# A change to a kernel

A Trainium2 kernel in raw Bass. Each change is traced through the code before it is run; then its result is given, and at the end why.

## The inputs

From the reference program:

~~~python
kernel_name = 'mk_perceiver_d4_seqx_r4_d57b8e'
~~~

The reference program's inputs, by name, type and shape:

~~~text
x: float32 [1, 128, 256]
ctx_1024: float32 [1, 12544, 256]
fside_SxS2_0: float32 [128, 12544]
fside_BxS2_0: float32 [1, 12544]
mask_BxS2_ik0: int32 [1, 12544]
mask_Bx1x1xS2_fk0: float32 [1, 1, 1, 12544]
L0_xattn_q_w: float32 [256, 256]
L0_xattn_q_b: float32 [256]
L0_xattn_k_w: float32 [256, 256]
L0_xattn_k_b: float32 [256]
L0_xattn_v_w: float32 [256, 256]
L0_xattn_v_b: float32 [256]
L0_attn_Wq: float32 [256, 256]
L0_attn_bq: float32 [256]
L0_attn_Wk: float32 [256, 256]
L0_attn_bk: float32 [256]
L0_attn_Wv: float32 [256, 256]
L0_attn_bv: float32 [256]
L0_ffn_Wg: float32 [256, 16]
L0_ffn_bg: float32 [16]
L0_ffn_w1: float32 [16, 256, 256]
L0_ffn_b1: float32 [16, 1]
L0_ffn_w2: float32 [16, 256, 256]
L0_ffn_b2: float32 [16, 1]
L0_ffn_w3: float32 [16, 256, 256]
L0_ffn_b3: float32 [16, 1]
L1_xattn_Wk: float32 [256, 256]
L1_xattn_bk: float32 [256]
L1_xattn_Wv: float32 [256, 256]
L1_xattn_bv: float32 [256]
L1_xattn_Wq: float32 [256, 256]
L1_xattn_bq: float32 [256]
L1_xattn_Wo: float32 [256, 256]
L1_xattn_bo: float32 [256]
L1_attn_Wq: float32 [256, 256]
L1_attn_Wk: float32 [256, 256]
L1_attn_Wv: float32 [256, 256]
L1_attn_Wb: float32 [256, 4]
L1_attn_conv_q_w: float32 [256, 4]
L1_attn_conv_k_w: float32 [256, 4]
L1_attn_conv_v_w: float32 [256, 4]
L1_attn_ms_w3: float32 [256, 3]
L1_attn_ms_w15: float32 [256, 15]
L1_attn_ms_w31: float32 [256, 31]
L1_attn_kernel_mix_w: float32 [192, 64]
L1_attn_channel_mixer_w: float32 [256, 256]
L1_attn_fusion_w1: float32 [268, 512]
L1_attn_fusion_b1: float32 [512]
L1_attn_fusion_w2: float32 [512, 12]
L1_attn_fusion_b2: float32 [12]
L1_attn_o_norm_w: float32 [64]
L1_attn_Wo: float32 [256, 256]
L1_ffn_gate_w: float32 [256, 8]
L1_ffn_w1: float32 [8, 256, 512]
L1_ffn_b1: float32 [8, 512]
L1_ffn_ln1_g: float32 [8, 512]
L1_ffn_ln1_b: float32 [8, 512]
L1_ffn_w2: float32 [8, 512, 256]
L1_ffn_b2: float32 [8, 256]
L1_ffn_ln_g: float32 [256]
L1_ffn_ln_b: float32 [256]
L2_xattn_wq: float32 [256, 256]
L2_xattn_bq: float32 [256]
L2_xattn_wk: float32 [256, 256]
L2_xattn_bk: float32 [256]
L2_xattn_wv: float32 [256, 256]
L2_xattn_bv: float32 [256]
L2_xattn_wo: float32 [256, 256]
L2_xattn_bo: float32 [256]
L2_attn_W: float32 [256, 768]
L2_ffn_w1: float32 [256, 1024]
L2_ffn_b1: float32 [1024]
L2_ffn_w2: float32 [1024, 256]
L2_ffn_b2: float32 [256]
L3_xattn_Wq: float32 [256, 256]
L3_xattn_bq: float32 [256]
L3_xattn_Wk: float32 [256, 256]
L3_xattn_bk: float32 [256]
L3_xattn_Wv: float32 [256, 256]
L3_xattn_bv: float32 [256]
L3_xattn_Wo: float32 [256, 256]
L3_xattn_bo: float32 [256]
L3_attn_ln_w: float32 [256]
L3_attn_ln_b: float32 [256]
L3_attn_w_qkv: float32 [768, 256]
L3_attn_w_out: float32 [256, 256]
L3_ffn_centroids: float32 [8, 256]
L3_ffn_ln_g: float32 [8, 256]
L3_ffn_ln_b: float32 [8, 256]
L3_ffn_w1: float32 [8, 1024, 256]
L3_ffn_b1: float32 [8, 1024]
L3_ffn_w2: float32 [8, 256, 1024]
L3_ffn_b2: float32 [8, 256]
~~~

## The kernel

This version passes the check below. Parts that the changes do not touch are left out, as marked.

~~~python
from contextlib import ExitStack
import numpy as np
import concourse.bass as bass
from concourse import mybir
F32 = mybir.dt.float32
I32 = mybir.dt.int32
F32R = mybir.dt.float32r
ALU = mybir.AluOpType
ACT = mybir.ActivationFunctionType
AX = mybir.AxisListType.X
P = 128
D = 256
DC = D // P
NKEYS = 12544
# ... lines 15 to 18 left out
class Module:
    def __init__(self, nc, name):
        self.nc, self.name, self.stack, self.sems = nc, name, ExitStack(), {}
    def sb(self, name, shape, dtype=F32):
        return self.stack.enter_context(self.nc.sbuf_tensor(f"{self.name}_{name}", shape, dtype))
    def ps(self, name, shape=(P, 512), dtype=F32):
        return self.stack.enter_context(self.nc.psum_tensor(f"{self.name}_{name}", list(shape), dtype))
    def sem(self, name):
        if name not in self.sems:
            self.sems[name] = self.nc.alloc_semaphore(f"{self.name}_{name}")
        return self.sems[name]
# ... lines 30 to 50 left out
def cross_attention(nc, st, name, w, mask_kind):
    m = Module(nc, name)
    sb, ps, sem = m.sb, m.ps, m.sem
# ... lines 54 to 59 left out
    xnT = sb("xnT", [P, DC, P])
# ... lines 61 to 94 left out
    p_proj, p_oT = ps("p_proj"), ps("p_oT")
    HIGH, LOW = 0, 1
    PRODUCTS = ((HIGH, HIGH), (HIGH, LOW), (LOW, HIGH))
# ... lines 98 to 129 left out
    with nc.Block() as block:
        @block.sync
        def _(e):
            ctx_dram = w["ctxT"].rearrange("(c p) n -> p c n", p=P)
            def load(b, odd):
# ... lines 135 to 142 left out
                if mask_kind:
                    if late:
                        e.wait_ge(sem("mask_made"), b - 1)
                    src = w["mask"]
# ... lines 147 to 219 left out
        def _(e):
# ... lines 221 to 224 left out
            def project(b, odd, part, half=None):
# ... lines 226 to 233 left out
                steps = [(a, c, c == 0 and a == PRODUCTS[0], c == DC - 1 and a == PRODUCTS[-1])
# ... lines 235 to 346 left out
                i.then_inc(sem("out_made"), 1)
        @block.scalar
        def _(e):
            e.wait_ge(sem("stats"), 2)
            e.activation(rstd[:, 0:1], rstd[:, 1:2], ACT.Sqrt).then_inc(sem("root"), 1)
            def copy_proj(b, odd, part):
                nk = keys(b)
                e.wait_ge(sem("projected"), b * 4 + part + 1)
                if part < 2:
                    e.activation(kT[:, odd, HIGH, part, 0:nk], p_proj[:, 0:nk], ACT.Identity,
                                 bias=bias_k[:, part:part + 1]).then_inc(sem("k_high"), 1)
# ... lines 358 to 367 left out
            def body(b, odd):
                first, last = isinstance(b, int) and b == 0, isinstance(b, int) and b == LAST
                nk = keys(b)
                for h in range(HX):
# ... lines 372 to 374 left out
                    e.activation(prob[:, h % P_RING, 0:nk], p_s[h % S_RING][:, 0:nk], ACT.Exp,
                                 bias=neg_max[:, odd, h:h + 1]).then_inc(sem("exped"), 1)
# ... lines 377 to 408 left out
        def _(e):
# ... lines 410 to 423 left out
            def k_low(b, odd, part):
                nk = keys(b)
                e.wait_ge(sem("k_high"), b * 2 + part + 1)
                e.scalar_tensor_tensor(kT[:, odd, LOW, part, 0:nk], p_proj[:, 0:nk], bias_k[:, part:part + 1],
                                       kT[:, odd, HIGH, part, 0:nk].bitcast(F32), ALU.add,
                                       ALU.subtract).then_inc(sem("proj_copied"), 1)
# ... lines 430 to 518 left out
            if has_wo:
# ... lines 520 to 523 left out
                e.wait_ge(sem("out_made"), 1)
# ... lines 525 to 531 left out
NB = NKEYS // KB2
QUADS = 4
SLOTS = 8
WAVES = 16
LAG = 7
RING = 3
# ... lines 538 to 541 left out
PRODUCTS = ((HIGH, HIGH), (HIGH, LOW), (LOW, HIGH))
def cross_attention_turned(nc, st, name, w, mask_kind):
    m = Module(nc, name)
    sb, ps, sem = m.sb, m.ps, m.sem
# ... lines 546 to 552 left out
    xnT = sb("xnT", [P, DC, P])
# ... lines 554 to 559 left out
    ones = sb("ones", [2, P])
# ... lines 561 to 585 left out
    p_proj, p_oT = ps("p_proj"), ps("p_oT")
# ... lines 587 to 606 left out
    with nc.Block() as block:
        @block.sync
        def _(e):
# ... lines 610 to 617 left out
            def stack(b):
                odd = b % 2
                if b >= 2:
                    e.wait_ge(sem("s_made"), s_done(s_at((b - 2) * WAVES + 15, 1)))
# ... lines 622 to 668 left out
        def _(e):
            e.memset(ones[:], 1.0).then_inc(sem("ones_made"), 1)
            e.wait_ge(sem("ones_made"), 1)
            e.tensor_scalar(minus[:], ones[:], -1.0, None, ALU.mult).then_inc(sem("minus_made"), 1)
# ... lines 673 to 676 left out
            else:
                e.nop().then_inc(sem("nat_set"), 1)
# ... lines 679 to 683 left out
            def make_mask():
                e.wait_ge(sem("mask_loaded"), 16)
                if mask_kind == "int":
                    e.tensor_scalar(mask[:], raw[:], 0.0, -BIG, ALU.is_gt, ALU.mult).then_inc(sem("mask_split"), 1)
# ... lines 688 to 692 left out
                e.tensor_tensor(mask_part[:, LOW], mask[:], mask_part[:, HIGH].bitcast(F32), ALU.subtract).then_inc(sem("mask_split"), 1)
            def split_ctx(b):
# ... lines 695 to 700 left out
                e.tensor_tensor(ctx_part[:, odd, LOW], ctx[:], ctx_part[:, odd, HIGH].bitcast(F32),
                                ALU.subtract).then_inc(sem("ctx_split"), 1)
# ... lines 703 to 705 left out
            def take_step(b):
# ... lines 707 to 709 left out
                e.tensor_tensor(step[:], tops[:, b % 2, :, 2], top[:, b % 2], ALU.subtract).then_inc(sem("stepped"), 1)
# ... lines 711 to 728 left out
        def _(e):
            def project(b, i, bank):
                odd = b % 2
                steps = [(a, c, c == 0 and a == PRODUCTS[0], c == DC - 1 and a == PRODUCTS[-1])
                         for a in PRODUCTS for c in range(DC)]
                if i < 4:
                    part, half = i // 2, i % 2
# ... lines 736 to 752 left out
            def maxima(g, r):
                b, j, half = g // WAVES, g // 4 % 4, g % 4 // 2
# ... lines 755 to 764 left out
            def scores(u):
                b, half = u // WAVES, u % 4 // 2
# ... lines 767 to 784 left out
            def values(k):
                q, half = k // 2, k % 2
# ... lines 787 to 817 left out
            e.matmul(s_bank[1][:, 0:D], ones[0:1, :], bias_q[:], start=False, stop=True).then_inc(sem("q_made"), 1)
# ... lines 819 to 850 left out
            if has_wo:
# ... lines 852 to 859 left out
                mm.then_inc(sem("out_made"), 1)
        @block.scalar
        def _(e):
            def evacuate(b, i, bank):
                e.wait_ge(sem("projected"), b * ITEMS + i + 1)
                if i < 4:
                    part, half = i // 2, i % 2
                    if i == 0 and b >= 2:
                        for j in range(QUADS):
                            e.wait_ge(sem(f"k_stacked_{b % 2}_{j}"), b // 2 * 6 * 16)
                    e.activation(kT[:, b % 2, HIGH, part, half * HALF:(half + 1) * HALF], bank[:, 0:HALF], ACT.Identity,
                                 bias=bias_k[:, part:part + 1]).then_inc(sem("k_high"), 1)
                else:
                    tt = v_tiles(i)
                    if i == 4 and b >= 2:
                        e.wait_ge(sem("valued"), 8 * (b - 1))
                    e.activation(v[:, b % 2, tt[0]:tt[0] + len(tt), :, 0:HD],
                                 bank[:, 0:len(tt) * D].rearrange("p (t h d) -> p t h d", t=len(tt), h=HX),
                                 ACT.Copy).then_inc(sem("v_made"), 1)
            def exps(u, r):
                k, half = u // 2, u % 4 // 2
# ... lines 881 to 909 left out
            for i, bank in enumerate([p_proj] + m_bank):
                evacuate(0, i, bank)
# ... lines 912 to 914 left out
            for i, bank in enumerate([s_bank[2], p_oT, s_bank[0], p_proj]):
                evacuate(0, 4 + i, bank)
            for g in range(LAST_G):
# ... lines 918 to 921 left out
                if u % WAVES == 2 and u > 2:
                    copy_out(u // WAVES - 1)
                if g % 2 == 1 and g // WAVES + 1 < NB:
                    evacuate(g // WAVES + 1, g % WAVES // 2, p_proj)
                if g % 4 == 1 and 0 <= g // 4 - 1 < NB * QUADS:
                    copy_q(g // 4 - 1)
                if g % WAVES == 4 and g > 4 and g // WAVES - 1 < NB:
                    rise(g // WAVES - 1)
        @block.vector
        def _(e):
            def k_low(b, i, bank):
                part, keys = i // 2, slice(i % 2 * HALF, (i % 2 + 1) * HALF)
                e.wait_ge(sem("k_high"), 4 * b + i + 1)
                e.scalar_tensor_tensor(kT[:, b % 2, LOW, part, keys], bank[:, 0:HALF], bias_k[:, part:part + 1],
                                       kT[:, b % 2, HIGH, part, keys].bitcast(F32), ALU.add, ALU.subtract).then_inc(sem("k_split"), 1)
# ... lines 937 to 944 left out
            e.tensor_scalar(xn[:], x[:], mean_var[:, 0:1], rstd[:, 1:2], ALU.subtract, ALU.mult).then_inc(sem("normed"), 1)
            e.wait_ge(sem("xn_turned"), 1)
            e.tensor_copy(xnT[:].rearrange("p c n -> p (c n)"), s_bank[0][:, 0:D]).then_inc(sem("xnT_copied"), 1)
            e.wait_ge(sem("k_weights_high"), 1)
            e.tensor_tensor(wk_part[:, LOW], wk, wk_part[:, HIGH].bitcast(F32), ALU.subtract).then_inc(sem("k_weights_split"), 1)
            e.wait_ge(sem("ctx_0_high"), 1)
            e.tensor_tensor(ctx_part[:, 0, LOW], ctx[:], ctx_part[:, 0, HIGH].bitcast(F32), ALU.subtract).then_inc(sem("ctx_0_split"), 1)
            e.wait_ge(sem("v_weights_high"), 1)
            e.tensor_tensor(wv_part[:, LOW], wv, wv_part[:, HIGH].bitcast(F32), ALU.subtract).then_inc(sem("v_weights_split"), 1)
            e.wait_ge(sem("k_bias"), 16)
            for i, bank in enumerate([p_proj] + m_bank):
                k_low(0, i, bank)
# ... lines 957 to 962 left out
            e.scalar_tensor_tensor(heads[:, :, 2 * HD:3 * HD].bitcast(F32R), made, float(HD) ** -0.5, heads[:, :, 0:HD],
                                   ALU.mult, ALU.subtract).then_inc(sem("nat_filled"), 1)
# ... lines 965 to 967 left out
            def top_of(g, r):
                b, half = g // WAVES, g % 4 // 2
                n, h = m_at(g, r), g // 4 % 4 * 4 + g % 2 * 2 + r
                e.wait_ge(sem("m_made"), m_done(n))
                e.tensor_reduce(tops[:, b % 2, h, half:half + 1], m_bank[n % RING][:, 0:HALF], AX,
# ... lines 973 to 984 left out
            def split_top(q):
# ... lines 986 to 994 left out
                e.tensor_tensor(columns(q, LOW).bitcast(F32R), t, columns(q, HIGH), ALU.subtract).then_inc(sem("raised"), 1)
            def accumulate(b):
                n = m_o_at(b)
                e.wait_ge(sem("m_made"), m_done(n))
                e.wait_ge(sem("scaled"), b + 1)
                a = acc[:, :, 0:HD + 1]
                e.tensor_tensor(a, a, m_bank[n % RING][:].rearrange("p (h d) -> p h d", h=HX)[:, :, 0:HD + 1],
                                ALU.add).then_inc(sem("m_free"), 1)
            for g in range(LAST_G):
# ... lines 1004 to 1009 stand in the diff
                    top_of(g, 1)
                if g % 4 == 0 and 0 < g <= WAVE_END:
# ... lines 1012 to 1019 stand in the diff
            for p in range(2):
                e.tensor_tensor(o[:, p * P:(p + 1) * P].rearrange("q (j r d) -> q j r d", j=4, r=2),
                                acc[:].rearrange("q (j p r) d -> q p j r d", j=4, p=2)[:, p, :, :, 0:HD],
                                rsum[:].rearrange("q (j p r) -> q p j r", j=4, p=2)[:, p].unsqueeze(3).broadcast_to([P, 4, 2, HD]),
                                ALU.mult).then_inc(sem("rsum"), 1)
            e.wait_ge(sem("rsum"), 3)
            e.wait_ge(sem("out_weights"), 48 if has_wo else 16)
            e.tensor_tensor(o[:], o[:], bias_v[:], ALU.add).then_inc(sem("o_final"), 1)
            e.wait_ge(sem("o_final"), 1)
            if has_wo:
# ... lines 1030 to 1033 left out
                e.wait_ge(sem("out_made"), 1)
                e.tensor_tensor(x[:], x[:], p_proj[:, 0:D], ALU.add)
# ... lines 1036 to 1040 left out
    def link(i):
        count[0] += 1
        i.then_inc(sem, 1)
        e.wait_ge(sem, count[0])
# ... lines 1045 to 1047 left out
def norm_vector(e, m, link, tag, scratch, src, out, eps=1e-5):
    stats, mean_var, rstd = scratch
    link(e.bn_stats(stats[:], src))
# ... lines 1051 to 1054 left out
    e.tensor_scalar(out, src, mean_var[:, 0:1], rstd[:, 1:2], ALU.subtract, ALU.mult).then_inc(m.sem(f"{tag}_normed"), 1)
# ... lines 1056 to 1059 left out
def turn_chunks(e, ident, bank, src, chunks=DC):
    for c in range(chunks):
        i = e.transpose(bank[:, c * P:(c + 1) * P], src[:, c * P:(c + 1) * P], ident[:])
# ... lines 1063 to 1073 left out
def chunked(w):
    return w.rearrange("(c p) n -> p c n", p=P)
def one_head_attention(nc, st, name, w, kind):
    m = Module(nc, name)
    sb, ps, sem = m.sb, m.ps, m.sem
    x, ident = st["x"], st["ident"]
    columns = kind == "columns"
    scale = float(D) ** -0.5
    scratch = norm_scratch(m, "ln")
    xn, xnT = sb("xn", [P, D]), sb("xnT", [P, DC, P])
# ... lines 1084 to 1090 left out
    p_x, p_q, p_k, p_v, p_s, p_t, p_o = (ps(n) for n in ("p_x", "p_q", "p_k", "p_v", "p_s", "p_t", "p_o"))
    loads = [(wq, chunked(w["wq"])), (wk, chunked(w["wk"])), (wv, chunked(w["wv"])), (mask, w["mask"])]
    if columns:
        loads += [(bq, w["bq"]), (bk, w["bk"]), (bv, w["bv"])]
    with nc.Block() as block:
        @block.sync
        def _(e):
            for t, src in loads:
                e.dma_start(t[:], src).then_inc(sem("weights"), 16)
        @block.tensor
        def _(e):
# ... lines 1102 to 1104 left out
            e.wait_ge(sem("weights"), 16 * len(loads))
            project_turned(e, p_q, wq, xnT)
            project_turned(e, p_k, wk, xnT).then_inc(sem("qk_made"), 1)
            project_rows(e, p_v[:, 0:D], xnT, wv).then_inc(sem("v_made"), 1)
# ... lines 1109 to 1123 left out
            e.matmul(p_o[:, 0:D], probs_by_key[:], v[:], start=True, stop=True).then_inc(sem("out_made"), 1)
        @block.scalar
        def _(e):
            norm_scalar(e, m, "ln", scratch)
            e.wait_ge(sem("qk_made"), 1)
            e.wait_ge(sem("weights"), 16 * len(loads))
            for c in range(DC):
                part = p_k[:, c * P:(c + 1) * P]
                i = e.activation(kT[:, c, :], part, ACT.Identity, bias=bk[:, c:c + 1]) if columns else \
# ... lines 1133 to 1138 left out
            e.activation(prob[:], s[:], ACT.Exp, bias=low[:, 0:1], accum_out=total[:]).then_inc(sem("exped"), 1)
        @block.vector
        def _(e):
# ... lines 1142 to 1144 left out
            e.tensor_copy(xnT[:].rearrange("p c n -> p (c n)"), p_x[:, 0:D]).then_inc(sem("xnT_copied"), 1)
            e.wait_ge(sem("qk_made"), 1)
            e.wait_ge(sem("weights"), 16 * len(loads))
# ... lines 1148 to 1166 left out
            if columns:
                e.tensor_scalar(prob[:], prob[:], inv[:, 0:1], None, ALU.mult).then_inc(sem("prob_scaled"), 1)
                e.wait_ge(sem("out_made"), 1)
                e.tensor_tensor(x[:], x[:], p_o[:, 0:D], ALU.add)
            else:
                e.wait_ge(sem("prob_turned"), 1)
                e.tensor_copy(probT[:], p_t[:, 0:P]).then_inc(sem("probT_copied"), 1)
                e.wait_ge(sem("out_made"), 1)
                e.scalar_tensor_tensor(x[:], p_o[:, 0:D], inv[:, 0:1], x[:], ALU.mult, ALU.add)
    m.end()
def token_choice_experts(nc, st, name, w):
    m = Module(nc, name)
    sb, ps, sem = m.sb, m.ps, m.sem
    x, ident = st["x"], st["ident"]
    E, K, RING = 16, 64, 8
    scratch = norm_scratch(m, "ln")
    xn, xnT = sb("xn", [P, D]), sb("xnT", [P, DC, P])
    wg, bg = sb("wg", [P, DC, E]), sb("bg", [E, 1])
    b12, b3 = sb("b12", [P, 2, E]), sb("b3", [E, 1])
    w1, w2, w3 = (sb(n, [P, RING, DC, D]) for n in ("w1", "w2", "w3"))
    logits = sb("logits", [E, P])
    top, low, total, inv = (sb(n, [E, 1]) for n in ("top", "low", "total", "inv"))
    prob, left, taken, best = sb("prob", [E, P]), sb("left", [E, P]), sb("taken", [E, P]), sb("best", [E, 8])
# ... lines 1190 to 1193 left out
    with nc.Block() as block:
        @block.sync
        def _(e):
            for t, src in ((wg, chunked(w["wg"])), (bg, w["bg"]), (b12, w["b12"]), (b3, w["b3"])):
                e.dma_start(t[:], src).then_inc(sem("gate_weights"), 16)
            for x_ in range(E):
                if x_ >= RING:
                    e.wait_ge(sem("y_made"), x_ - RING + 1)
                for t, src in ((w1, w["w1"]), (w2, w["w2"]), (w3, w["w3"])):
                    e.dma_start(t[:, x_ % RING, :, :], chunked(src[x_])).then_inc(sem(f"expert_loaded_{x_ % RING}"), 16)
        @block.tensor
        def _(e):
# ... lines 1206 to 1212 left out
            def layers(x_, k):
                r = x_ % 2
                if k == 1:
# ... lines 1216 to 1218 left out
                    project_turned(e, p_h1[r], w1[:, x_ % RING], xnT).then_inc(sem("h1_made"), 1)
                if k == 2:
# ... lines 1221 to 1223 left out
                    project_turned(e, p_h2[r], w2[:, x_ % RING], h1[:, r]).then_inc(sem("h2_made"), 1)
# ... lines 1225 to 1241 left out
        def _(e):
            norm_scalar(e, m, "ln", scratch)
            e.wait_ge(sem("low"), 1)
            e.activation(prob[:], logits[:], ACT.Exp, bias=low[:, 0:1], accum_out=total[:]).then_inc(sem("exped"), 1)
            for x_ in range(E):
# ... lines 1247 to 1250 left out
                e.activation(h1[:, x_ % 2].rearrange("p c n -> p (c n)"), p_h1[x_ % 2][:, 0:D], ACT.Relu,
                             bias=b12[:, 0, x_:x_ + 1]).then_inc(sem("h1_done"), 1)
# ... lines 1253 to 1255 left out
                e.activation(h2[:, x_ % 2].rearrange("p c n -> p (c n)"), p_h2[x_ % 2][:, 0:D], ACT.Relu,
                             bias=b12[:, 1, x_:x_ + 1]).then_inc(sem("h2_done"), 1)
        @block.vector
        def _(e):
# ... lines 1260 to 1262 left out
            e.tensor_copy(xnT[:].rearrange("p c n -> p (c n)"), p_w[:, 0:D]).then_inc(sem("xnT_copied"), 1)
# ... lines 1264 to 1271 left out
            for k in range(K // 8):
                src = prob if k == 0 else left
# ... lines 1274 to 1276 left out
            e.tensor_tensor(taken[:], prob[:], left[:], ALU.mult).then_inc(sem("taken"), 1)
# ... lines 1278 to 1287 left out
def top_two_experts(nc, st, name, w):
    m = Module(nc, name)
    sb, ps, sem = m.sb, m.ps, m.sem
    x, ident = st["x"], st["ident"]
    E, H = 8, 512
    HC = H // P
    scratch, scratch2 = norm_scratch(m, "ln"), norm_scratch(m, "out")
    xn, xnT = sb("xn", [P, D]), sb("xnT", [P, DC, P])
    gate = sb("gate", [P, DC, E])
    w1 = sb("w1", [P, E, DC, H])
    w2 = sb("w2", [P, E, HC, D])
    b1 = sb("b1", [1, E, H])
    g1, b1n = sb("g1", [P, E, HC]), sb("b1n", [P, E, HC])
    b2 = sb("b2", [E, D])
    out_g, out_b = sb("out_g", [P, D]), sb("out_b", [P, D])
    ones = sb("ones", [1, P])
    logits, total, inv, low = sb("logits", [P, E]), sb("total", [P, 1]), sb("inv", [P, 1]), sb("low", [P, 1])
    gates, best, wanted = sb("gates", [P, 2 * E]), sb("best", [P, 8]), sb("wanted", [P, 8])
    left, chosen, weight = sb("left", [P, 2 * E]), sb("chosen", [P, E]), sb("weight", [P, E])
# ... lines 1307 to 1312 left out
    p_h, p_t, p_y = ([ps(f"{n}{i}") for i in range(2)] for n in ("p_h", "p_t", "p_y"))
    with nc.Block() as block:
        @block.sync
        def _(e):
            small = ((gate, chunked(w["gate"])), (b1, w["b1"]), (g1, w["g1"]), (b1n, w["b1n"]), (b2, w["b2"]),
                     (out_g, w["out_g"]), (out_b, w["out_b"]))
            for t, src in small:
                e.dma_start(t[:], src).then_inc(sem("small_weights"), 16)
            for x_ in range(E):
                e.dma_start(w1[:, x_], chunked(w["w1"][x_])).then_inc(sem(f"w1_loaded_{x_}"), 16)
            for x_ in range(E):
                e.dma_start(w2[:, x_], chunked(w["w2"][x_])).then_inc(sem(f"w2_loaded_{x_}"), 16)
        @block.gpsimd
        def _(e):
            e.memset(ones[:], 1.0).then_inc(sem("constants"), 1)
# ... lines 1328 to 1332 left out
        def _(e):
# ... lines 1334 to 1337 left out
            project_rows(e, p_g[:, 0:E], xnT, gate).then_inc(sem("gated"), 1)
            e.wait_ge(sem("constants"), 1 + E + 8)
            for x_ in range(E):
                e.wait_ge(sem(f"w1_loaded_{x_}"), 16)
# ... lines 1342 to 1346 left out
                i.then_inc(sem("h_made"), 1)
# ... lines 1348 to 1350 left out
            e.matmul(p_g[:, 0:D], weightT[:], b2[:], start=True, stop=True).then_inc(sem("b2_made"), 1)
            def second(x_):
# ... lines 1353 to 1356 left out
                project_rows(e, p_y[x_ % 2][:, 0:D], a[:, x_ % 2], w2[:, x_], HC).then_inc(sem("y_made"), 1)
# ... lines 1358 to 1366 left out
        def _(e):
            norm_scalar(e, m, "ln", scratch)
            e.wait_ge(sem("low"), 1)
            e.activation(gates[:, 0:E], logits[:], ACT.Exp, bias=low[:, 0:1], accum_out=total[:]).then_inc(sem("exped"), 1)
            for x_ in range(E):
                e.wait_ge(sem("h_made"), x_ + 1)
                e.copy(h[:, x_], p_h[x_ % 2][:]).then_inc(sem("h_copied"), 1)
# ... lines 1374 to 1376 left out
            for x_ in range(E):
# ... lines 1378 to 1380 left out
                for c in range(HC):
                    i = e.activation(a[:, x_ % 2, c, :], p_t[x_ % 2][:, c * P:(c + 1) * P], ACT.Gelu,
                                     bias=b1n[:, x_, c:c + 1], scale=g1[:, x_, c:c + 1])
# ... lines 1384 to 1386 left out
        def _(e):
# ... lines 1388 to 1390 left out
            e.tensor_copy(xnT[:].rearrange("p c n -> p (c n)"), p_x[:, 0:D]).then_inc(sem("xnT_copied"), 1)
# ... lines 1392 to 1420 left out
            for x_ in range(E):
                e.tensor_scalar(h[:, x_], h[:, x_], mean_var[:, x_, 0:1], rstd[:, 1, x_:x_ + 1],
                                ALU.subtract, ALU.mult).then_inc(sem("h_normed"), 1)
# ... lines 1424 to 1439 left out
def delta_rule_attention(nc, st, name, w):
    m = Module(nc, name)
    sb, ps, sem = m.sb, m.ps, m.sem
    x, ident = st["x"], st["ident"]
    NH, HW = 4, 64
    LEVELS = 7
    H2 = 2 * D
    HC = H2 // P
    G = 3 * NH
    scratch = norm_scratch(m, "ln")
    xn, xnT = sb("xn", [P, D]), sb("xnT", [P, DC, P])
# ... lines 1451 to 1495 left out
    def half(h):
        return slice(HW * (h % 2), HW * (h % 2) + HW), h // 2
    with nc.Block() as block:
        @block.sync
        def _(e):
            for n, (t, src) in enumerate(loads):
                e.dma_start(t, src).then_inc(sem("first_weights" if n < first_loads else "weights"), 16)
# ... lines 1503 to 1507 left out
        def _(e):
# ... lines 1509 to 1512 left out
            for i in range(3):
                project_turned(e, bank[1 + i], wqkv[:, i], xnT).then_inc(sem("qkv_made"), 1)
            project_rows(e, bank[0][:, 0:NH], xnT, wb).then_inc(sem("beta_made"), 1)
# ... lines 1516 to 1521 left out
            for n, (src, b) in enumerate(((nat[:, 1], 1), (kb[:], 2), (nat[:, 0], 3))):
                e.wait_ge(sem("rows_ready"), n + 1)
                turn_chunks(e, ident, bank[b], src.rearrange("p a b -> p (a b)")).then_inc(sem("rows_turned"), 1)
# ... lines 1525 to 1548 left out
            e.wait_ge(sem("weights"), ALL)
            e.wait_ge(sem("ms_made"), 1)
            for unit in range(12):
                h, j, scale, chunk, side = unit // 3, unit % 3, unit // 4, unit // 2 % 2, unit % 2
# ... lines 1553 to 1576 left out
            project_rows(e, bank[2][:, 0:D], oT, wo).then_inc(sem("out_made"), 1)
        @block.scalar
        def _(e):
# ... lines 1580 to 1591 left out
            for n, (dst, b) in enumerate(((kT, 1), (kbT, 2), (qT, 3))):
                e.wait_ge(sem("rows_turned"), n + 1)
                e.copy(flat(dst), bank[b][:, 0:D]).then_inc(sem("turned_copied"), 1)
# ... lines 1595 to 1599 left out
            e.wait_ge(sem("weights"), ALL)
# ... lines 1601 to 1608 left out
        def _(e):
# ... lines 1610 to 1612 left out
            e.tensor_copy(flat(xnT), bank[0][:, 0:D]).then_inc(sem("xnT_copied"), 1)
            e.wait_ge(sem("first_weights"), FIRST)
            for i in range(3):
                e.wait_ge(sem("pre_copied"), i + 1)
                for j in range(4):
                    for c in range(DC):
                        src, tap, dst = pre[:, i, c, j:j + P], short[:, i, c, j:j + 1], conv[:, i, c, :]
                        t = e.tensor_scalar(dst, src, tap, None, ALU.mult) if j == 0 else \
                            e.scalar_tensor_tensor(dst, src, tap, dst, ALU.mult, ALU.add)
# ... lines 1622 to 1628 left out
                e.nop().then_inc(sem("convolved"), 1)
# ... lines 1630 to 1643 left out
            e.nop().then_inc(sem("branch_copied"), 1)
# ... lines 1645 to 1648 left out
            e.nop().then_inc(sem("rows_ready"), 1)
# ... lines 1650 to 1653 left out
            e.nop().then_inc(sem("rows_ready"), 1)
            e.wait_ge(sem("weights"), ALL)
            for n, (dst, out) in enumerate(((AT, 2), (locT, 6))):
                e.wait_ge(sem("products"), n + 1)
                for odd in range(2):
                    d = dst[:, odd:NH:2, :]
# ... lines 1660 to 1669 left out
            def convolve(first, last):
                for k in range(first, min(last, len(every_tap))):
                    s, j = every_tap[k]
                    at = LEAD - (TAPS[s] - 1) + j
                    for c in range(DC):
                        src, tap, dst = vpad[:, c, at:at + P], taps[s][:, c, j:j + 1], ms[:, s, c, :]
                        i = e.tensor_scalar(dst, src, tap, None, ALU.mult) if j == 0 else \
                            e.scalar_tensor_tensor(dst, src, tap, dst, ALU.mult, ALU.add)
                        i.then_inc(sem("ms_taps"), 1)
                    e.wait_ge(sem("ms_taps"), 2 * (k + 1))
            def quarter(level):
                link(e.tensor_tensor(BT[:, level % 2], AT[:], below[:, level, :].unsqueeze(1).broadcast_to([P, NH, P]), ALU.mult))
            quarter(0)
            for level in range(LEVELS):
                e.nop().then_inc(sem("B_masked"), 1)
# ... lines 1685 to 1688 left out
                if level + 1 < LEVELS:
                    quarter(level + 1)
# ... lines 1691 to 1693 left out
                link(e.tensor_tensor(flat(X), flat(X), bank[1][:], ALU.subtract))
                link(e.tensor_tensor(flat(XT), flat(XT), bank[0][:], ALU.subtract))
                e.nop().then_inc(sem("X_updated"), 1)
            e.nop().then_inc(sem("ms_made"), 1)
# ... lines 1698 to 1705 left out
            e.nop().then_inc(sem("means_made"), 1)
# ... lines 1707 to 1711 left out
            e.tensor_tensor(lg[:], lg[:], mx[:].unsqueeze(2).broadcast_to([P, NH, 3]), ALU.subtract).then_inc(sem("lg_shifted"), 1)
# ... lines 1713 to 1731 left out
            e.tensor_copy(flat(oT), bank[1][:, 0:D]).then_inc(sem("oT_copied"), 1)
            e.wait_ge(sem("out_made"), 1)
            e.tensor_tensor(x[:], x[:], bank[2][:, 0:D], ALU.add)
    m.end()
STEP = 256.0
MAGIC = 1.5 * 2.0 ** 23
def rounded_ffn(nc, st, name, w):
    m = Module(nc, name)
# ... lines 1740 to 1819 stand in the diff
    sb, ps, sem = m.sb, m.ps, m.sem
    x, ident = st["x"], st["ident"]
    NH, HW = 4, 64
    scratch, scratch2 = norm_scratch(m, "ln"), norm_scratch(m, "ln2")
    xn, xa, xaT = sb("xn", [P, D]), sb("xa", [P, D]), sb("xaT", [P, DC, P])
    ln_w, ln_b = sb("ln_w", [P, D]), sb("ln_b", [P, D])
    wqkv, wo = sb("wqkv", [P, DC, 3 * D]), sb("wo", [P, DC, D])
    cos, sin = sb("cos", [P, HW]), sb("sin", [P, HW])
# ... lines 1828 to 1836 left out
    p_x, p_qk, p_v, p_t, p_o = (ps(n) for n in ("p_x", "p_qk", "p_v", "p_t", "p_o"))
    p_s = [ps(f"p_s{i}") for i in range(2)]
    loads = ((ln_w, w["ln_w"]), (ln_b, w["ln_b"]), (wqkv, chunked(w["wqkv"])), (wo, chunked(w["wo"])),
             (cos, w["cos"]), (sin, w["sin"]), (mask, w["mask"]))
    with nc.Block() as block:
        @block.sync
        def _(e):
            for t, src in loads:
                e.dma_start(t[:], src).then_inc(sem("weights"), 16)
        @block.tensor
        def _(e):
# ... lines 1848 to 1855 left out
            for h in range(NH):
                r = slice(HW * (h % 2), HW * (h % 2) + HW)
# ... lines 1858 to 1866 left out
            for h in range(NH):
                i = e.matmul(p_o[:, h * HW:(h + 1) * HW], probT[:, h, :], v[:, h * HW:(h + 1) * HW], start=True, stop=True)
# ... lines 1869 to 1872 left out
            project_rows(e, p_v[:, 0:D], oT, wo).then_inc(sem("out_made"), 1)
        @block.scalar
        def _(e):
# ... lines 1876 to 1880 left out
            for h in range(NH):
                e.activation(prob[:, h, :], s[:, h, :], ACT.Exp, bias=low[:, h:h + 1],
                             accum_out=total[:, h:h + 1]).then_inc(sem("exped"), 1)
        @block.vector
        def _(e):
# ... lines 1886 to 1890 left out
            e.wait_ge(sem("weights"), 16 * len(loads))
# ... lines 1892 to 1898 left out
            H = HW // 2
            link(e.tensor_tensor(turn[:, :, 0:H], qk[:, :, H:HW], over(sin, 0, H), ALU.mult))
            link(e.tensor_tensor(turn[:, :, H:HW], qk[:, :, 0:H], over(sin, H, HW), ALU.mult))
# ... lines 1902 to 1916 left out
            e.tensor_tensor(o[:], p_o[:, 0:D].rearrange("p (h d) -> p h d", h=NH),
# ... lines 1918 to 1921 left out
            e.wait_ge(sem("out_made"), 1)
            e.tensor_tensor(x[:], x[:], p_v[:, 0:D], ALU.add)
    m.end()
def nearest_expert(nc, st, name, w):
    m = Module(nc, name)
    sb, ps, sem = m.sb, m.ps, m.sem
    x, ident = st["x"], st["ident"]
    E, F, RING = 8, 1024, 4
    FC = F // P
    scratch, scratch2 = norm_scratch(m, "ln"), norm_scratch(m, "ln2")
    xn, xnT, xh, xhT = sb("xn", [P, D]), sb("xnT", [P, DC, P]), sb("xh", [P, D]), sb("xhT", [P, DC, P])
    cent = sb("cent", [P, DC, E])
    g, b = sb("g", [P, E, DC]), sb("b", [P, E, DC])
    b1, b2 = sb("b1", [P, E, FC]), sb("b2", [E, D])
    w1, w2 = sb("w1", [P, RING, DC, F]), sb("w2", [P, RING, FC, D])
    aff, best = sb("aff", [P, 2 * E]), sb("best", [P, 8])
    wanted, left, one = sb("wanted", [P, 8]), sb("left", [P, 2 * E]), sb("one", [P, E])
# ... lines 1939 to 1942 left out
    p_h = [ps(f"p_h{i}", [P, F]) for i in range(2)]
    p_y = [ps(f"p_y{i}") for i in range(2)]
    small = ((cent, chunked(w["cent"])), (g, w["g"]), (b, w["b"]), (b1, w["b1"]), (b2, w["b2"]))
    with nc.Block() as block:
        @block.sync
        def _(e):
            for t, src in small:
                e.dma_start(t[:], src).then_inc(sem("small_weights"), 16)
            for x_ in range(E):
                if x_ >= RING:
                    e.wait_ge(sem("y_made"), x_ - RING + 1)
                e.dma_start(w1[:, x_ % RING], chunked(w["w1"][x_])).then_inc(sem(f"expert_loaded_{x_ % RING}"), 16)
                e.dma_start(w2[:, x_ % RING], chunked(w["w2"][x_])).then_inc(sem(f"expert_loaded_{x_ % RING}"), 16)
        @block.tensor
        def _(e):
# ... lines 1958 to 1961 left out
            project_rows(e, p_g[:, 0:E], xnT, cent).then_inc(sem("aff_made"), 1)
            e.wait_ge(sem("ln2_normed"), 1)
            turn_chunks(e, ident, p_x, xh).then_inc(sem("xh_turned"), 1)
            def first(x_):
# ... lines 1966 to 1970 left out
                project_turned(e, p_h[x_ % 2], w1[:, x_ % RING], xe[:, x_ % 2], FC).then_inc(sem("h_made"), 1)
            def second(x_):
# ... lines 1973 to 1976 left out
                project_rows(e, p_y[x_ % 2][:, 0:D], h[:, x_ % 2], w2[:, x_ % RING], FC).then_inc(sem("y_made"), 1)
            for n in range(E + 1):
                if n < E:
                    first(n)
                if n == 1:
# ... lines 1982 to 1984 left out
                    e.matmul(p_g[:, 0:D], weightT[:], b2[:], start=True, stop=True).then_inc(sem("b2_made"), 1)
# ... lines 1986 to 1994 left out
        def _(e):
# ... lines 1996 to 2000 left out
            for x_ in range(E):
                e.wait_ge(sem("h_made"), x_ + 1)
# ... lines 2003 to 2008 left out
        def _(e):
# ... lines 2010 to 2012 left out
            e.tensor_copy(xnT[:].rearrange("p c n -> p (c n)"), p_x[:, 0:D]).then_inc(sem("xnT_copied"), 1)
# ... lines 2014 to 2017 left out
            def affine(x_):
                if x_ >= 2:
                    e.wait_ge(sem("h_made"), x_ - 1)
# ... lines 2021 to 2048 left out
            for x_ in range(E):
                e.wait_ge(sem("h_made"), x_ + 1)
# ... lines 2051 to 2062 left out
def build(nc, a, modules=None):
# ... lines 2064 to 2097 left out
    def L0_ffn():
        token_choice_experts(nc, st, "L0f", {"wg": a["L0_ffn_Wg"], "bg": a["L0_ffn_bg"], "b12": a["L0_ffn_b12"],
                             "b3": a["L0_ffn_b3"], "w1": a["L0_ffn_w1"], "w2": a["L0_ffn_w2"], "w3": a["L0_ffn_w3"]})
# ... lines 2101 to 2106 left out
    def L1_ffn():
        top_two_experts(nc, st, "L1f", {"gate": a["L1_ffn_gate_w"], "w1": a["L1_ffn_w1"], "b1": a["L1_ffn_b1"],
                        "g1": a["L1_ffn_ln1_g"], "b1n": a["L1_ffn_ln1_b"], "w2": a["L1_ffn_w2"],
                        "b2": a["L1_ffn_b2"], "out_g": a["L1_ffn_ln_g"], "out_b": a["L1_ffn_ln_b"]})
    def L2_ffn():
        rounded_ffn(nc, st, "L2f", {n: a[f"L2_ffn_{n}"] for n in ("w1", "b1", "w2", "b2")})
# ... lines 2113 to 2116 left out
    def L3_ffn():
        nearest_expert(nc, st, "L3f", {"cent": a["L3_ffn_centroids"], "g": a["L3_ffn_ln_g"], "b": a["L3_ffn_ln_b"],
                       "w1": a["L3_ffn_w1"], "b1": a["L3_ffn_b1"], "w2": a["L3_ffn_w2"], "b2": a["L3_ffn_b2"]})
# ... lines 2120 to 2131 left out
def lay_out(inputs):
    a = {n: np.asarray(v) for n, v in inputs.items()}
    col = lambda v: np.ascontiguousarray(v.reshape(-1, P).T)
    row = lambda v: np.ascontiguousarray(np.broadcast_to(v.reshape(1, -1), (P, v.size)))
    T = lambda v: np.ascontiguousarray(np.swapaxes(v, -1, -2))
# ... lines 2137 to 2145 left out
    for n in ("L0_xattn_k_b", "L1_xattn_bk", "L2_xattn_bk", "L3_xattn_bk"):
        out[n] = col(a[n])
# ... lines 2148 to 2160 left out
    for n in ("L0_attn_bq", "L0_attn_bk", "L1_attn_fusion_b1"):
        out[n] = col(a[n])
# ... lines 2163 to 2167 left out
        out[n] = per_expert(a[n])
    channels = lambda v: v.reshape(DC, P, -1).transpose(1, 0, 2)
    out["L1_attn_short"] = np.stack([channels(a[f"L1_attn_conv_{n}_w"]) for n in "qkv"], axis=1)
    for n in (3, 15, 31):
        out[f"L1_attn_ms{n}"] = channels(a[f"L1_attn_ms_w{n}"])
    mix = a["L1_attn_kernel_mix_w"].reshape(3, 64, 64).transpose(1, 0, 2)
    out["L1_attn_mix"] = np.zeros((P, 2, 3, 64), np.float32)
    out["L1_attn_mix"][:64, 0], out["L1_attn_mix"][64:, 1] = mix, mix
# ... lines 2176 to 2182 stand in the diff
    gap = i[:, None] - i[None, :]
    out["c_window"] = np.where((gap >= 0) & (gap < 32), 0.0, -BIG).astype(np.float32)
    out["c_below"] = np.stack([((i[None, :] // (2 * s) == i[:, None] // (2 * s)) & (i[None, :] % (2 * s) >= s)
                                & (i[:, None] % (2 * s) < s)) for s in (1, 2, 4, 8, 16, 32, 64)],
                              axis=1).astype(np.float32)
    inv = (1.0 / 10000.0 ** (np.arange(0, 64, 2, dtype=np.float32) / 64)).astype(np.float32)
    angle = i.astype(np.float32)[:, None] * np.concatenate([inv, inv])[None, :]
    out["c_cos"] = np.cos(angle).astype(np.float32)
# ... lines 2191 to 2205 left out
~~~

## The check

Each version is built for the chip and then run in the instruction-level simulator with its race detector on. The run must end, and the outputs must be finite and agree with the reference within bounds. A version can fail by a data race, a semaphore race, a deadlock, NaN or inf, wrong values, a read of memory that it has not written, or a refusal by the build. The simulator fills memory that was never written with NaN and refuses most reads of bytes that still belong to an earlier tile.

## Change 1, to the kernel above

~~~diff
--- before.py
+++ after.py
@@ -1004,6 +1004,8 @@
                 u = g - LAG
                 if g < WAVE_END:
                     top_of(g, 0)
+                if g % 2 == 0 and g // WAVES + 1 < NB and 0 < g % WAVES <= 8:
+                    k_low(g // WAVES + 1, g % WAVES // 2 - 1, p_proj)
                 if g % 4 == 0 and 0 < g <= WAVE_END:
                     raise_top(g // 4 - 1)
                 if g < WAVE_END:
@@ -1012,8 +1014,6 @@
                     split_top(g // 4 - 1)
                 if u % WAVES == 4 and u > 4:
                     accumulate(u // WAVES - 1)
-                if g % 2 == 0 and g // WAVES + 1 < NB and 0 < g % WAVES <= 8:
-                    k_low(g // WAVES + 1, g % WAVES // 2 - 1, p_proj)
             e.wait_ge(sem("m_free"), m_done(m_o_at(NB - 1)))
             e.reciprocal(rsum[:], acc[:, :, HD]).then_inc(sem("rsum"), 1)
             e.wait_ge(sem("rsum"), 1)
@@ -1740,80 +1740,106 @@
     sb, ps, sem = m.sb, m.ps, m.sem
     x, ident = st["x"], st["ident"]
     F = 1024
-    FC = F // P
+    FC, H = F // P, F // 2
     scratch = norm_scratch(m, "ln")
     xn, xnT = sb("xn", [P, D]), sb("xnT", [P, DC, P])
     w1, w2 = sb("w1", [P, DC, F]), sb("w2", [P, FC, D])
-    b1, b2 = sb("b1", [1, F]), sb("b2", [1, D])
-    ones = sb("ones", [1, P])
-    h, c, left, frac = sb("h", [P, F]), sb("c", [P, F]), sb("left", [P, 2, F]), sb("frac", [P, F])
-    y, flag = sb("y", [P, 2, F]), sb("flag", [P, F])
+    b1, b1_steps, b2 = sb("b1", [P, FC]), sb("b1_steps", [P, FC]), sb("b2", [1, D])
+    steps = sb("steps", [1, P])
+    quarter, warm = sb("quarter", [P, 1]), sb("warm", [P, 1])
+    h, c, away, above = (sb(n, [P, 2, H]) for n in ("h", "c", "away", "above"))
+    piece = sb("piece", [P, 2, H])
+    y = sb("y", [P, 2, 2, H])
     hT = sb("hT", [P, FC, P])
     out = sb("out", [P, D])
     p_x, p_o = ps("p_x"), ps("p_o")
-    p_h = ps("p_h", [P, F])
+    p_h = [ps(f"p_h{i}", [P, 2 * P]) for i in range(4)]
     with nc.Block() as block:
         @block.sync
         def _(e):
-            for t, src in ((w1, chunked(w["w1"])), (w2, chunked(w["w2"])), (b1, w["b1"]), (b2, w["b2"])):
-                e.dma_start(t[:], src).then_inc(sem("weights"), 16)
+            e.dma_start(b1[:], w["b1"]).then_inc(sem("b1_loaded"), 16)
+            for half in range(2):
+                e.dma_start(w1[:, :, half * H:(half + 1) * H],
+                            chunked(w["w1"])[:, :, half * H:(half + 1) * H]).then_inc(sem("w1_loaded"), 16)
+            e.dma_start(w2[:], chunked(w["w2"])).then_inc(sem("w2_loaded"), 16)
+            e.dma_start(b2[:], w["b2"]).then_inc(sem("w2_loaded"), 16)
         @block.gpsimd
         def _(e):
-            e.memset(ones[:], 1.0).then_inc(sem("ones"), 1)
+            e.memset(quarter[:], 0.25).then_inc(sem("quarter"), 1)
+            e.memset(steps[:], STEP).then_inc(sem("steps"), 1)
+            e.wait_ge(sem("b1_loaded"), 16)
+            e.tensor_scalar(b1_steps[:], b1[:], STEP, None, ALU.mult).then_inc(sem("b1_scaled"), 1)
         @block.tensor
         def _(e):
             e.wait_ge(sem("ln_normed"), 1)
             turn_chunks(e, ident, p_x, xn).then_inc(sem("xn_turned"), 1)
             e.wait_ge(sem("xnT_copied"), 1)
-            e.wait_ge(sem("weights"), 64)
-            e.wait_ge(sem("ones"), 1)
-            for fc in range(FC):
-                f = slice(fc * P, (fc + 1) * P)
-                for k in range(DC):
-                    e.matmul(p_h[:, f], w1[:, k, f], xnT[:, k, :], start=k == 0, stop=False)
-                i = e.matmul(p_h[:, f], b1[:, f], ones[:], start=False, stop=True)
-            i.then_inc(sem("h_made"), 1)
-            e.wait_ge(sem("h_done"), 1)
-            for fc in range(FC):
-                e.matmul(p_o[:, 0:D], hT[:, fc, :], w2[:, fc, :], start=fc == 0, stop=False)
-            e.matmul(p_o[:, 0:D], ones[:], b2[:], start=False, stop=True).then_inc(sem("out_made"), 1)
+            for pair in range(4):
+                if pair % 2 == 0:
+                    e.wait_ge(sem("w1_loaded"), 16 * (pair // 2 + 1))
+                for n in range(2):
+                    f = slice((2 * pair + n) * P, (2 * pair + n + 1) * P)
+                    for k in range(DC):
+                        i = e.matmul(p_h[pair][:, n * P:(n + 1) * P], w1[:, k, f], xnT[:, k, :], start=k == 0, stop=k == DC - 1)
+                i.then_inc(sem("h_made"), 1)
+            e.wait_ge(sem("w2_loaded"), 32)
+            for half in range(2):
+                e.wait_ge(sem("h_done"), half + 1)
+                for fc in range(half * 4, half * 4 + 4):
+                    e.matmul(p_o[:, 0:D], hT[:, fc, :], w2[:, fc, :], start=fc == 0, stop=False)
+            e.wait_ge(sem("steps"), 1)
+            e.matmul(p_o[:, 0:D], steps[:], b2[:], start=False, stop=True).then_inc(sem("out_made"), 1)
         @block.scalar
         def _(e):
             norm_scalar(e, m, "ln", scratch)
-            for k in range(2):
-                e.wait_ge(sem("piece_ends"), k + 1)
-                e.activation(y[:, k, :], left[:, k, :], ACT.Gelu).then_inc(sem("gelus"), 1)
+            e.wait_ge(sem("quarter"), 1)
+            e.activation(warm[:], quarter[:], ACT.Gelu).then_inc(sem("warmed"), 1)
+            e.wait_ge(sem("b1_scaled"), 1)
+            def evacuate(pair):
+                e.wait_ge(sem("h_made"), pair + 1)
+                for n in range(2):
+                    fc = 2 * pair + n
+                    e.activation(h[:, fc // 4, fc % 4 * P:(fc % 4 + 1) * P], p_h[pair][:, n * P:(n + 1) * P], ACT.Identity,
+                                 bias=b1_steps[:, fc:fc + 1], scale=STEP).then_inc(sem("h_out"), 1)
+            def ends(half):
+                e.wait_ge(sem("pieces"), half + 1)
+                e.activation(y[:, half, 0], piece[:, half], ACT.Gelu, scale=0.25).then_inc(sem("ends"), 1)
+                e.activation(y[:, half, 1], piece[:, half], ACT.Gelu, bias=quarter[:], scale=0.25).then_inc(sem("ends"), 1)
+            evacuate(0)
+            evacuate(1)
+            evacuate(2)
+            ends(0)
+            evacuate(3)
+            ends(1)
         @block.vector
         def _(e):
             link = chain(e, sem("vector_chain"))
             norm_vector(e, m, link, "ln", scratch, x[:], xn[:])
             e.wait_ge(sem("xn_turned"), 1)
             e.tensor_copy(xnT[:].rearrange("p c n -> p (c n)"), p_x[:, 0:D]).then_inc(sem("xnT_copied"), 1)
-            def rounded(dst, src):
-                link(e.tensor_scalar(dst, src, STEP, MAGIC, ALU.mult, ALU.add))
-                link(e.tensor_scalar(dst, dst, MAGIC, 1.0 / STEP, ALU.subtract, ALU.mult))
-            e.wait_ge(sem("h_made"), 1)
-            rounded(h[:], p_h[:])
-            link(e.tensor_scalar(c[:], h[:], -4.0, 4.0, ALU.max, ALU.min))
-            link(e.tensor_scalar(frac[:], c[:], 4.0, -63.0 / 128, ALU.mult, ALU.add))
-            link(e.tensor_scalar(frac[:], frac[:], MAGIC, MAGIC, ALU.add, ALU.subtract))
-            e.tensor_scalar(left[:, 0, :], frac[:], 0.25, None, ALU.mult).then_inc(sem("piece_ends"), 1)
-            e.wait_ge(sem("piece_ends"), 1)
-            e.tensor_scalar(left[:, 1, :], left[:, 0, :], 0.25, None, ALU.add).then_inc(sem("piece_ends"), 1)
-            link(e.tensor_tensor(frac[:], c[:], left[:, 0, :], ALU.subtract))
-            e.wait_ge(sem("gelus"), 2)
-            link(e.tensor_tensor(y[:, 1, :], y[:, 1, :], y[:, 0, :], ALU.subtract))
-            link(e.scalar_tensor_tensor(y[:, 1, :], frac[:], 4.0, y[:, 1, :], ALU.mult, ALU.mult))
-            link(e.tensor_tensor(y[:, 0, :], y[:, 0, :], y[:, 1, :], ALU.add))
-            link(e.scalar_tensor_tensor(flag[:], h[:], -4.0, y[:, 0, :], ALU.is_ge, ALU.mult))
-            link(e.scalar_tensor_tensor(flag[:], h[:], 4.0, flag[:], ALU.is_le, ALU.mult))
-            link(e.scalar_tensor_tensor(c[:], h[:], 4.0, h[:], ALU.is_gt, ALU.mult))
-            link(e.tensor_tensor(c[:], c[:], flag[:], ALU.add))
-            rounded(hT[:].rearrange("p c n -> p (c n)"), c[:])
-            e.nop().then_inc(sem("h_done"), 1)
+            for half in range(2):
+                hh, cc, pc, aw, ab = h[:, half], c[:, half], piece[:, half], away[:, half], above[:, half]
+                y0, y1 = y[:, half, 0], y[:, half, 1]
+                e.wait_ge(sem("h_out"), 4 * half + 4)
+                link(e.tensor_scalar(hh, hh, MAGIC, MAGIC, ALU.add, ALU.subtract))
+                link(e.tensor_scalar(cc, hh, -4.0 * STEP, 4.0 * STEP, ALU.max, ALU.min))
+                link(e.tensor_scalar(pc, cc, 4.0 / STEP, -63.0 / 128, ALU.mult, ALU.add))
+                e.tensor_scalar(pc, pc, MAGIC, MAGIC, ALU.add, ALU.subtract).then_inc(sem("pieces"), 1)
+                e.tensor_scalar(ab, hh, 4.0 * STEP, 0.0, ALU.subtract, ALU.max).then_inc(sem("above"), 1)
+                e.wait_ge(sem("pieces"), half + 1)
+                e.scalar_tensor_tensor(aw, pc, -STEP / 4, cc, ALU.mult, ALU.add).then_inc(sem("away"), 1)
+                e.wait_ge(sem("ends"), 2 * half + 2)
+                link(e.tensor_tensor(y1, y1, y0, ALU.subtract))
+                e.wait_ge(sem("away"), half + 1)
+                link(e.scalar_tensor_tensor(y1, aw, 4.0 / STEP, y1, ALU.mult, ALU.mult))
+                link(e.tensor_tensor(y0, y0, y1, ALU.add))
+                e.wait_ge(sem("above"), half + 1)
+                link(e.scalar_tensor_tensor(y0, y0, STEP, ab, ALU.mult, ALU.add))
+                e.tensor_scalar(hT[:, half * 4:half * 4 + 4].rearrange("p c n -> p (c n)"), y0, MAGIC, MAGIC,
+                                ALU.add, ALU.subtract).then_inc(sem("h_done"), 1)
             e.wait_ge(sem("out_made"), 1)
-            rounded(out[:], p_o[:, 0:D])
-            e.tensor_tensor(x[:], x[:], out[:], ALU.add)
+            link(e.tensor_scalar(out[:], p_o[:, 0:D], MAGIC, MAGIC, ALU.add, ALU.subtract))
+            e.scalar_tensor_tensor(x[:], out[:], 1.0 / STEP, x[:], ALU.mult, ALU.add)
     m.end()
 def window_attention(nc, st, name, w):
     m = Module(nc, name)
@@ -2176,7 +2202,7 @@
     out["L0_ffn_bg"] = a["L0_ffn_bg"].reshape(16, 1)
     out["L0_ffn_b12"] = np.broadcast_to(np.stack([a["L0_ffn_b1"][:, 0], a["L0_ffn_b2"][:, 0]])[None], (P, 2, 16))
     out["L1_ffn_b1"] = a["L1_ffn_b1"][None]
-    out["L2_ffn_b1"], out["L2_ffn_b2"] = a["L2_ffn_b1"][None], a["L2_ffn_b2"][None]
+    out["L2_ffn_b1"], out["L2_ffn_b2"] = col(a["L2_ffn_b1"]), a["L2_ffn_b2"][None]
     i = np.arange(P)
     out["c_after"] = np.where(i[None, :] >= i[:, None], 0.0, -BIG).astype(np.float32)
     out["c_upper"] = (i[None, :] >= i[:, None]).astype(np.float32)
~~~

### Trace

1. The diff, hunk by hunk.
   - Turned cross attention, vector loop: the `k_low(...)` call on `p_proj` moves from after `accumulate` to between `top_of(g, 0)` and `raise_top`.
   - `rounded_ffn`, buffers: `b1` becomes `[P, FC]`. New are `b1_steps`, `steps`, `quarter`, `warm`, `piece`, `away`, `above`, a `y` split by half, and four PSUM tensors `p_h{i}` of `[P, 256]`.
   - Sync: `b1_loaded`, `w1_loaded` (two DMAs), `w2_loaded` (two DMAs).
   - Gpsimd: two memsets and a scaled bias.
   - Tensor: four pairs of column blocks, then the output in two halves.
   - Scalar: a warming Gelu, evacuations, two Gelus per half.
   - Vector: arithmetic in units of 1/256, per half.
   - `lay_out`: `L2_ffn_b1` goes through `col`.

2. Does the moved `k_low` close a cycle? It runs at g%16 = 2, 4, 6, 8 with i = 0, 1, 2, 3 and waits `k_high` at `4 * b + i + 1`. Scalar supplies this at g%16 = 1, 3, 5, 7 through `evacuate(b+1, g % WAVES // 2, p_proj)`. At g = 4 the call now precedes `raise_top(0)` and `top_of(4, 1)`. Scalar's g = 3 has u = -4, so it has no exps yet. At g = 8 the call precedes `raise_top(1)`; scalar's g = 7 handles u = 0, which belongs to quad 0, raised at g = 4. A middle block, g = 24, precedes `raise_top(5)`; scalar's g = 23 handles u = 16, quad 4, raised at g = 20. No printed producer needs the instructions that now follow. The exact place of `project` in the tensor loop is left out. `k_split` is a different semaphore from `m_free`, and the order of `m_free` increments is unchanged. Nothing printed breaks here.

3. Bias layout: `col` makes column fc hold v[fc*128 + p], shape `[128, 8]`, matching `b1`. Gpsimd waits `b1_loaded` at 16, one DMA, then writes `b1_steps`; scalar waits `b1_scaled`. All operands are SBUF. `quarter` is memset and waited on by scalar before `warm` reads it. `steps` is waited on before its matmul.

4. Sync against tensor on `w1`. The loop issues two DMAs with no wait between:
   `for half in range(2): e.dma_start(w1[:, :, half * H:...]...).then_inc(sem("w1_loaded"), 16)`.
   Tensor waits `e.wait_ge(sem("w1_loaded"), 16 * (pair // 2 + 1))` for even pairs: pair 0 waits 16, pair 2 waits 32. Final count 32.
   Does 16 mean that half 0 landed? The Trainium skill's page "DMA: Bandwidth & Descriptors" states that a DMA's increment comes as single steps from up to 16 engines that finish independently, that DMAs on one issuing engine do not complete in FIFO order, and that two in-flight DMAs sharing one semaphore let a wait for the first's total be filled by the second's increments. Here both DMAs are outstanding with the same semaphore. Pair 0 then reads `w1[:, k, 0:256]`, bytes of DMA 0, and value 16 may include increments of DMA 1.

5. Is there another line that orders half 0 before pair 0? Tensor's earlier waits are `ln_normed` and `xnT_copied`, both fed by the compute path and not by these DMAs. Sync has no wait in the block. `b1_loaded` covers another transfer. So the wait at 16 is the only guard, and different increments can meet it. In `one_head_attention` and the old `rounded_ffn` the passing code waits for the full sum where one semaphore covers several loads (`16 * len(loads)`, the old `weights` at 64), and in `top_two_experts` it names one semaphore per transfer where it consumes progressively (`w1_loaded_{x_}`). `w2_loaded` at 32 is the full sum of two and is sound. The wait at 32 for pair 2 is also sound.

6. PSUM banks. `p_h0` to `p_h3` are 256 fp32 = 1024 bytes each, half a bank. If they are packed, `p_h0` and `p_h1` share a 2 KiB bank, and tensor writes pair 1 while scalar reads pair 0 after `h_made` reaches 1. The page "PSUM — Partial Sum Buffer" says two engines on one bank and quadrant collide even at disjoint columns. Whether the raw allocator pads to a bank is not shown, so this stays a possibility. Within a pair, the second block's `start` clears bits only after the first block's group has finished, so sums stay right.

7. Scalar and vector counts. `h_out` rises 2 per pair: half 0 needs 4 (pairs 0, 1), half 1 needs 8. `pieces` reaches 1, then 2; `ends` waits 2, then 4. Scalar order is evacuate 0, 1, 2, ends 0, evacuate 3, ends 1. Vector half 0 needs pairs 0 and 1 and, since ends 0 comes behind evacuate 2, pair 2; tensor makes every pair before it waits `h_done`, so no cycle appears. `ab` and `aw` have their own waits before use, and `pc` is waited on before `aw` reads it. `y0` and `y1` are overwritten by vector only after both Gelus. Tensor waits `h_done` at 1, then 2. Final `out` is linked before `x` is updated.

8. Values. piece = round(4c/256 - 63/128), away = c - 64*piece, and the slope factor 4/256 reproduces the old interpolation. At c = 1024, piece is 16 and gelu(4)*256 is about 1023.97; adding h - 1024 and rounding gives h. At c = -1024 the result is about -0.03, which rounds to 0. `hT` carries a factor 256, `steps` gives 256*b2, and the last line divides by 256. Values agree apart from rare rounding flips.

9. Weighing. The arithmetic and the moved `k_low` hold on the printed lines. The shared `w1_loaded` semaphore with a partial wait is an ambiguity on every schedule that a race detector examines, and it is met at pair 0, before any scalar read of `p_h`. The possible bank sharing comes second and depends on the allocator. The forecast is a semaphore race at the wait for 16 on `w1_loaded`.

Verdict before the run: it fails with a semaphore race (chance of passing: 12 in 100).

### Result

The version failed with a semaphore race.

~~~text
SemaphoreRace: PE (I-24336) waits for semaphore $102 L2f_w1_loaded >= 16, which can be met by SP (I-24319) (incremented it to 16) and also by SP (I-24320) (incremented it to 32): on hardware the wait may pass after either.
~~~

## Trying a fix

Steps 4 and 5 found this fault. SP's I-24319 and I-24320 are the two unordered `w1` half loads, both counted on `$102`; PE's I-24336 is pair 0's wait for 16. A repair must give each half its own count. `w2_loaded` waits for its full 32.

~~~diff
--- before.py
+++ after.py
@@ -1761,5 +1761,5 @@
             for half in range(2):
                 e.dma_start(w1[:, :, half * H:(half + 1) * H],
-                            chunked(w["w1"])[:, :, half * H:(half + 1) * H]).then_inc(sem("w1_loaded"), 16)
+                            chunked(w["w1"])[:, :, half * H:(half + 1) * H]).then_inc(sem(f"w1_loaded_{half}"), 16)
             e.dma_start(w2[:], chunked(w["w2"])).then_inc(sem("w2_loaded"), 16)
             e.dma_start(b2[:], w["b2"]).then_inc(sem("w2_loaded"), 16)
@@ -1777,5 +1777,5 @@
             for pair in range(4):
                 if pair % 2 == 0:
-                    e.wait_ge(sem("w1_loaded"), 16 * (pair // 2 + 1))
+                    e.wait_ge(sem(f"w1_loaded_{pair // 2}"), 16)
                 for n in range(2):
                     f = slice((2 * pair + n) * P, (2 * pair + n + 1) * P)
~~~

Pair 0 waits for 16 on `w1_loaded_0` and pair 2 for 16 on `w1_loaded_1`; each count has one DMA behind it, so neither wait can be met by the other half. One semaphore more is allocated. The half-bank tensors `p_h0` to `p_h3` may still share banks between PE and scalar, and the moved `k_low` rests partly on left-out lines; both could hide a second fault, but a pass is likelier. Chance of passing: 84 in 100.

The patched version passed the check.

The run confirms that separate counts cure the race; the patched version was not run on a chip. They are not the only repair, as "must" says above: a wait for the full 32 before pair 0, or a wait on sync for the first half before it issues the second, would order the counts too, but the one gives up the start without half 1 and the other the overlap of the two DMAs. The two DMAs may still overlap, and pair 0 still starts without half 1, so the patch gives up neither an overlap nor a part of the change, at the price of one semaphore. The check asks for no other repair. The moved `k_low` and the half-bank `p_h` tensors passed with the rest, tested by no run alone.

## Why change 1 failed

A partial count of DMA increments is safe only if each increment it leaves out is ordered after the wait or after the increments it counts; the Trainium skill's page "DMA: Bandwidth & Descriptors" says why two DMAs in flight give neither. Before the change, tensor waited for 64 on `weights`, the full sum of four loads. A chip would be exposed too: pair 0 could read `w1[:, k, f]` before half 0 has landed.

The trace in hindsight. The forecast was right, by the right cause. Step 4 decided it, and step 5 excluded any other guard by listing the tensor waits.

Step 2 rested partly on left-out lines, since the place of `project` in the tensor loop is not printed. Step 6 left the bank layout of the four 1024-byte `p_h` tensors open, because the allocator is not shown. The failing result alone settles neither. The patched version keeps the moved `k_low`, the `p_h` tensors and the arithmetic of step 8, so the check accepts them there.

To carry over. When several DMAs share a semaphore and a wait takes a part of the total, check whether each DMA that the wait leaves out is ordered after the wait or after the completion of the DMAs that it counts. If one is ordered after neither, the partial count does not show which transfer has landed.
